# Deeper lookahead for the expert pipeline, with per-tile weight-column tables in place of packed expert words and a thinned set of semaphore waits

A Trainium2 kernel in raw Bass, reviewed for correctness before it was run.

## The reference

~~~python
import numpy as np
import jax
import jax.numpy as jnp
def _softmax(x, axis=-1):
    return jax.nn.softmax(x, axis=axis)
def _gelu(x):
    return jax.nn.gelu(x, approximate=True)
def _silu(x):
    return jax.nn.silu(x)
def _sigmoid(x):
    return jax.nn.sigmoid(x)
def _layernorm(x, axis=-1, eps=1e-05):
    m = jnp.mean(x, axis=axis, keepdims=True)
    v = jnp.var(x, axis=axis, keepdims=True)
    return (x - m) / jnp.sqrt(v + eps)
def _scatter_add(tgt, idx, src, axis=0):
    return tgt.at[idx].add(src)
def _segment_sum(src, seg, n):
    return jax.ops.segment_sum(src, seg, n)
kernel_name = 'mk_sandwich_d1_jaxref_r8_4f4f7a'
def setup_inputs(seed: int=0):
    np.random.seed(seed)
    _w = jnp.asarray
    def _L0_attn_setup():
        import jax, jax.numpy as jnp
        import numpy as np
        B, S, D = (4, 128, 128)
        H, M = (16, 64)
        HD = D // H
        key = jax.random.key(seed)
        ks = jax.random.split(key, 8)
        return {'query': jax.random.normal(ks[0], (B, S, D), dtype=jnp.float32), 'w_qkv': jax.random.normal(ks[1], (3 * D, D), dtype=jnp.float32) * D ** (-0.5), 'b_qkv': jax.random.normal(ks[2], (3 * D,), dtype=jnp.float32) * 0.02, 'w_out': jax.random.normal(ks[3], (D, D), dtype=jnp.float32) * D ** (-0.5), 'b_out': jax.random.normal(ks[4], (D,), dtype=jnp.float32) * 0.02, 'freq_q': jax.random.normal(ks[5], (H, M, HD), dtype=jnp.float32), 'freq_k': jax.random.normal(ks[6], (H, M, HD), dtype=jnp.float32), 'freq_v': jax.random.normal(ks[7], (H, M, HD), dtype=jnp.float32)}
    _L0_attn_in = _L0_attn_setup()
    def _L0_ffn_setup():
        import jax, jax.numpy as jnp
        import numpy as np
        B, S, H, F, E, K = (2, 128, 128, 256, 8, 2)
        key = jax.random.key(seed)
        ks = jax.random.split(key, 5)
        scale_h = 1.0 / np.sqrt(H)
        scale_f = 1.0 / np.sqrt(F)
        return {'inputs': jax.random.normal(ks[0], (B, S, H), dtype=jnp.float32), 'router_w': jax.random.normal(ks[1], (H, E), dtype=jnp.float32) * scale_h, 'w1': jax.random.normal(ks[2], (E, H, F), dtype=jnp.float32) * scale_h, 'w3': jax.random.normal(ks[3], (E, H, F), dtype=jnp.float32) * scale_h, 'w2': jax.random.normal(ks[4], (E, F, H), dtype=jnp.float32) * scale_f}
    _L0_ffn_in = _L0_ffn_setup()
    _d = {'L0_attn_query': _L0_attn_in['query'], 'L0_attn_w_qkv': _L0_attn_in['w_qkv'], 'L0_attn_b_qkv': _L0_attn_in['b_qkv'], 'L0_attn_w_out': _L0_attn_in['w_out'], 'L0_attn_b_out': _L0_attn_in['b_out'], 'L0_attn_freq_q': _L0_attn_in['freq_q'], 'L0_attn_freq_k': _L0_attn_in['freq_k'], 'L0_attn_freq_v': _L0_attn_in['freq_v'], 'L0_ffn_router_w': _L0_ffn_in['router_w'], 'L0_ffn_w1': _L0_ffn_in['w1'], 'L0_ffn_w3': _L0_ffn_in['w3'], 'L0_ffn_w2': _L0_ffn_in['w2']}
    _x0 = _d['L0_attn_query']
    _d['L0_attn_query'] = jax.random.normal(jax.random.fold_in(jax.random.key(seed), 1), (8, 512, 128), dtype=_x0.dtype)
    del _x0
    return _d
def reference(L0_attn_query, L0_attn_w_qkv, L0_attn_b_qkv, L0_attn_w_out, L0_attn_b_out, L0_attn_freq_q, L0_attn_freq_k, L0_attn_freq_v, L0_ffn_router_w, L0_ffn_w1, L0_ffn_w3, L0_ffn_w2):
    def _L0_attn_ref(query, w_qkv, b_qkv, w_out, b_out, freq_q, freq_k, freq_v):
        import jax, jax.numpy as jnp
        import numpy as np
        B, S, D = (4, 128, 128)
        H, M = (16, 64)
        HD = D // H
        b, s, d = query.shape
        h, m, hd = freq_q.shape
        fft_base = jnp.fft.fft(jnp.eye(s, dtype=jnp.float32)).astype(jnp.complex64)
        qkv = query @ w_qkv.T + b_qkv
        q, k, v = jnp.split(qkv, 3, axis=-1)
        def heads(x):
            return x.reshape(b, s, h, hd).transpose(0, 2, 1, 3)
        q, k, v = (heads(q), heads(k), heads(v))
        def to_freq(x):
            xc = x.astype(jnp.complex64)
            return jnp.einsum('bhsd,fs->bhfd', xc, jnp.conj(fft_base))
        def filt(xf, w):
            xt = xf[:, :, :m] * w.astype(jnp.complex64)[None]
            return jnp.pad(xt, ((0, 0), (0, 0), (0, s - m), (0, 0)))
        q_fft = filt(to_freq(q), freq_q)
        k_fft = filt(to_freq(k), freq_k)
        v_fft = filt(to_freq(v), freq_v)
        scores = jnp.sum(jnp.real(q_fft * jnp.conj(k_fft)), axis=-1, keepdims=True)
        attn = jax.nn.softmax(scores, axis=2)
        out_fft = attn.astype(jnp.complex64) * v_fft
        out = jnp.real(jnp.einsum('bhfd,fs->bhsd', out_fft, fft_base))
        out = out.transpose(0, 2, 1, 3).reshape(b, s, d)
        return out @ w_out.T + b_out
    def _L0_ffn_ref(inputs, router_w, w1, w3, w2):
        import jax, jax.numpy as jnp
        import numpy as np
        B, S, H, F, E, K = (2, 128, 128, 256, 8, 2)
        b, s, h = inputs.shape
        x = inputs.reshape(-1, h)
        logits = x @ router_w
        top_vals, top_idx = jax.lax.top_k(logits, K)
        importance = jax.nn.softmax(top_vals.astype(jnp.float32), axis=-1).astype(x.dtype)
        one_hot = top_idx[..., None] == jnp.arange(E)[None, None, :]
        combine = jnp.sum(jnp.where(one_hot, importance[..., None], 0.0), axis=1)
        gate = jax.nn.silu(jnp.einsum('th,ehf->etf', x, w1))
        up = jnp.einsum('th,ehf->etf', x, w3)
        expert_out = jnp.einsum('etf,efh->eth', gate * up, w2)
        out = jnp.einsum('te,eth->th', combine, expert_out)
        return out.reshape(b, s, h)
    x = L0_attn_query
    x = x + _layernorm(_L0_attn_ref(_layernorm(x, axis=-1), L0_attn_w_qkv, L0_attn_b_qkv, L0_attn_w_out, L0_attn_b_out, L0_attn_freq_q, L0_attn_freq_k, L0_attn_freq_v), axis=-1)
    x = x + _layernorm(_L0_ffn_ref(_layernorm(x, axis=-1), L0_ffn_router_w, L0_ffn_w1, L0_ffn_w3, L0_ffn_w2), axis=-1)
    return x
_drawn_inputs = setup_inputs
def setup_inputs(seed=0):
    import zlib
    import numpy as np
    out = dict(_drawn_inputs(seed))
    spreads = {}
    factors = {'L0_attn_b_out': 3.857}
    for name, (base, spread) in spreads.items():
        noise = np.random.default_rng([zlib.crc32(name.encode()), seed]).standard_normal(out[name].shape)
        drawn = base * np.exp(spread * noise) if base else spread * noise
        out[name] = jnp.asarray(drawn.astype(out[name].dtype))
    for name, factor in factors.items():
        out[name] = (out[name] * factor).astype(out[name].dtype)
    return out
~~~

## The kernel before

This version passed the check below.

Parts that the change does not touch are left out, as marked.

~~~python
from contextlib import ExitStack
import numpy as np
import concourse.bass as bass
from concourse import mybir
ALU = mybir.AluOpType
ACT = mybir.ActivationFunctionType
AX = mybir.AxisListType
F32 = mybir.dt.float32
F32R = mybir.dt.float32r
BF16 = mybir.dt.bfloat16
I32 = mybir.dt.int32
P = 128
B, S, D = 8, 512, 128
H, M, HD = 16, 64, 8
E, F = 8, 256
FC = F // P
EPS = 1e-5
CUT = float(S - M)
TS = S // P
SEQS = 2
NG = B // SEQS
TG = TS * SEQS
NT = NG * TG
STEP = 6
ET = 24
TURNS = NG * ET // STEP
TPG = ET // STEP
WORD = 3
NW = ET // WORD
SLOTS = ET * P
HALF = STEP // 2
ZLAG = TPG + 1
NLAG = ZLAG + TPG
ZT = TG // TPG
BIG = 3.0e38
assert SEQS * TS * P * 2 // P + E - 1 <= ET and ET % STEP == 0 and STEP % 2 == 0
def at_least(eng, sem, n):
    if isinstance(n, int) and n <= 0:
        return
    eng.wait_ge(sem, n)
def build(nc, x_in, wqkv_in, bqkv_in, wout_in, bout_in, fq_in, fk_in, fv_in, rw_in, w13_in, w2_in,
          ftab_in, ginv_in, ident_in, tri_in, rows_in, out):
    with ExitStack() as ctx:
        ctx.enter_context(nc.allow_low_precision(reason="sums of small whole numbers, kept as integers"))
        def sb(name, shape, dt=F32):
            return ctx.enter_context(nc.sbuf_tensor(name, shape, dt))
        def bank(name):
            return ctx.enter_context(nc.psum_tensor(name, [P, 512], F32))
        def sem(name):
            return ctx.enter_context(nc.semaphore(name))
        ftab = sb("ftab", [P, TS, P])
        ginv = sb("ginv", [P, S])
        ident = sb("ident", [P, P])
        tri_f = sb("tri_f", [P, P])
        tri = sb("tri", [P, P], BF16)
        ones = sb("ones", [P, P], BF16)
        fold = sb("fold", [P, M])
        rows = sb("rows", [P, 8 + 64 + 2 * NW * WORD * 7])
        e_down = rows[:, 0:8]
        t_keep = rows[:, 8:72]
        j_row = rows[:, 72:72 + ET * 7]
        j_pow = rows[:, 72 + ET * 7:72 + 2 * ET * 7]
        eps = sb("eps", [P, 1])
        wqkv = sb("wqkv", [P, 3 * D])
        bqkv = sb("bqkv", [P, 3 * D])
        wout = sb("wout", [P, D])
        bout = sb("bout", [P, D])
        fq = sb("fq", [P, D])
        fk = sb("fk", [P, D])
        fv = sb("fv", [P, D])
        fqk = sb("fqk", [P, D])
        rw = sb("rw", [P, E])
        w13 = sb("w13", [P, E * 2 * F])
        w13h = sb("w13h", [P, E * 2 * F], F32R)
        w13l = sb("w13l", [P, E * 2 * F], F32R)
        w2 = sb("w2", [P, FC, E * D])
        zero = sb("zero", [P, ET * P])
        x = sb("x", [P, NT, D])
        shift2 = sb("shift2", [P, NT])
        st1 = sb("st1", [P, TG, 6])
        mean1 = sb("mean1", [P, TG])
        dif1 = sb("dif1", [P, TG])
        m2_1 = sb("m2_1", [P, TG])
        sq1 = sb("sq1", [P, TG])
        var1 = sb("var1", [P, TG])
# ... lines 86 to 95 left out
        NH = SEQS * H
# ... lines 97 to 144 left out
        pos2 = sb("pos2", [P, E, TG])
        up = sb("up", [P, E], I32)
        tiles = sb("tiles", [P, E], I32)
        cum = sb("cum", [P, E])
        base = sb("base", [P, E])
        slot = sb("slot", [P, E, TG])
        pick1 = sb("pick1", [P, TG, E])
        pick2 = sb("pick2", [P, TG, E])
        slots = sb("slots", [P, NG, 2, TG], I32)
        before = sb("before", [1, ET * 7])
        before2 = sb("before2", [1, ET * 7])
        words = sb("words", [1, NG * NW], I32)
        xe = sb("xe", [P, STEP, D])
        xh = sb("xh", [P, 2, P], F32R)
        xl = sb("xl", [P, 2, P], F32R)
        gate = sb("gate", [P, 2, F])
        hid = sb("hid", [P, 2, F])
        hidt = sb("hidt", [P, 2, F])
        ye = sb("ye", [P, STEP, D])
        ya = sb("ya", [P, 2 * TG, D])
        yb = sb("yb", [P, 2 * TG, D])
# ... lines 166 to 179 left out
        xg = [nc.dram_tensor(f"xg{g}", [SLOTS, D], F32, kind="Internal").ap() for g in range(NG)]
        yg = [nc.dram_tensor(f"yg{g}", [SLOTS, D], F32, kind="Internal").ap() for g in range(NG)]
# ... lines 182 to 236 left out
        s_rows = sem("rows_copied")
        s_xn2p = sem("xn2_turned")
        s_xn2t = sem("xn2t_copied")
        s_lg = sem("logits_done")
        s_top = sem("top2_steps")
        s_cnt = sem("counts_ready")
        s_pfx = sem("prefix_done")
        s_rt = sem("route_steps")
        s_slots = sem("slots_ready")
        s_words = sem("words_ready")
        s_scat = sem("rows_scattered")
        s_gap = sem("gaps_ready")
        s_e2 = sem("gap_exp")
        s_wt = sem("weights_of_pairs")
        s_xeA = sem("rows_loaded_a")
        s_xeB = sem("rows_loaded_b")
        s_xt = sem("tile_turned")
        s_xh = sem("tile_high")
        s_xl = sem("tile_low")
        s_gu = sem("gate_up_done")
        s_silu = sem("silu_done")
        s_h = sem("hidden_ready")
        s_ht = sem("hidden_turned")
        s_hc = sem("hidden_copied")
        s_dn = sem("down_done")
        s_ye = sem("tile_out")
        s_stA = sem("tiles_stored_a")
# ... lines 264 to 279 left out
        N_ATT, N_EXP = 13, 2
        TOP, RT = 11, 11
        block = ctx.enter_context(nc.Block())
        @block.sync
        def _(sp):
            for g in range(NG):
                at_least(sp, s_x, 16 * g)
                sp.dma_start(x[:, g * TG:(g + 1) * TG, :], x_dram[g]).then_inc(s_x, 16)
                if g == 0:
                    sp.dma_start(w13[:], w13_in).then_inc(s_we, 16)
                    sp.dma_start(w2[:], w2_in).then_inc(s_we, 16)
            sp.wait_ge(s_zero, 1)
            for g in range(NG):
                sp.dma_start(xg[g].rearrange("(p j) d -> p (j d)", p=P), zero[:]).then_inc(s_xgz, 16)
            def tiles_of(dram, turn, half):
                g, r = turn // TPG, (turn % TPG * STEP + half * HALF) * P
                return dram[g][r:r + HALF * P, :].rearrange("(j p) d -> p j d", p=P)
            def load(turn, half):
                if turn % TPG == 0:
                    sp.wait_ge(s_scat, 16 * 2 * TG * (turn // TPG + 1))
                at_least(sp, s_xt, STEP * (turn - 1) + HALF * (half + 1))
                sp.dma_start(xe[:, half * HALF:(half + 1) * HALF, :], tiles_of(xg, turn, half)).then_inc(
                    (s_xeA, s_xeB)[half], 16)
            def store(turn, half):
                sp.wait_ge(s_ye, STEP * turn + HALF * (half + 1))
                sp.dma_start(tiles_of(yg, turn, half), ye[:, half * HALF:(half + 1) * HALF, :]).then_inc(
                    (s_stA, s_stB)[half], 16)
            def store_out(k):
                sp.wait_ge(s_out, (k + 1) * TG // 2)
                sp.dma_start(out_dram[k], x[:, k * TG // 2:(k + 1) * TG // 2, :]).then_inc(s_stored, 16)
            stored = 0
            load(0, 0)
# ... lines 312 to 324 left out
            while stored < 2 * NG:
                store_out(stored)
                stored += 1
            sp.wait_ge(s_stored, 16 * 2 * NG)
        @block.gpsimd
        def _(pool):
            nc.gpsimd.memset(zero[:], 0.0).then_inc(s_zero, 1)
            nc.gpsimd.memset(half[:], -0.5).then_inc(s_halves, 1)
            pool.wait_ge(s_xgz, 16 * NG)
            for g in range(NG):
                pool.wait_ge(s_xn2, TG * (g + 1))
# ... lines 336 to 344 left out
            for g in range(NG):
                pool.wait_ge(s_stA, 16 * TPG * (g + 1))
                pool.wait_ge(s_stB, 16 * TPG * (g + 1))
                for t in range(TG):
                    k = g * TG + t
# ... lines 350 to 361 left out
        def _(act):
            for dst, src in ((ftab[:], ftab_in.rearrange("(t p) f -> p t f", p=P)), (wqkv[:], wqkv_in),
                             (bqkv[:], bqkv_in), (fq[:], fq_in), (fk[:], fk_in), (fv[:], fv_in),
                             (ident[:], ident_in), (ginv[:], ginv_in), (wout[:], wout_in), (bout[:], bout_in),
                             (rw[:], rw_in), (tri_f[:], tri_in), (rows[:], rows_in)):
                act.dma_start(dst, src).then_inc(s_wa, 16)
            act.wait_ge(s_const, 1)
            act.sem_inc(s_rows, 1)
            def step(f, b):
                if b is not None:
                    act.wait_ge(s_oftp, b + 1)
                    nc.scalar.activation(oft[:], pb[4][:, 0:SEQS * P], ACT.Copy).then_inc(s_oft, 1)
                if f is not None:
                    act.wait_ge(s_var1, f + 1)
                    nc.scalar.activation(sd1[:], var1[:], ACT.Sqrt, bias=eps[:], scale=1.0 / D).then_inc(s_sd1, 1)
                    act.wait_ge(s_nm1, f + 1)
                    for t in range(TG):
                        nc.scalar.activation(xn[:, t, :], x[:, bass.ds(f * TG + t, 1), :].rearrange("p a d -> p (a d)"),
                                             ACT.Identity, bias=nm1[:, t:t + 1], scale=r1[:, t:t + 1]).then_inc(s_xn, 1)
                if b is not None:
                    act.wait_ge(s_var2, b + 1)
                    nc.scalar.activation(sd2[:], var2[:], ACT.Sqrt, bias=eps[:], scale=1.0 / D).then_inc(s_sd2, 1)
                if f is not None:
                    act.wait_ge(s_dft, f + 1)
                    nc.scalar.activation(xft[:], pb[0][:, 0:SEQS * P], ACT.Copy).then_inc(s_xft, 1)
                if b is not None:
                    act.wait_ge(s_var3, b + 1)
                    nc.scalar.activation(sd3[:], var3[:], ACT.Sqrt, bias=eps[:], scale=1.0 / D).then_inc(s_sd3, 1)
                    act.wait_ge(s_nm3, b + 1)
                    act.wait_ge(s_rows, b + 1)
                    for t in range(TG):
                        nc.scalar.activation(xn2[:, t, :], x[:, bass.ds(b * TG + t, 1), :].rearrange("p a d -> p (a d)"),
                                             ACT.Identity, bias=nm3[:, t:t + 1], scale=r3[:, t:t + 1]).then_inc(s_xn2, 1)
                    for q in range(SEQS):
                        act.wait_ge(s_xn2p, SEQS * b + q + 1)
                        nc.scalar.activation(xn2t[:, q, :], pb[5 + q][:], ACT.Copy).then_inc(s_xn2t, 1)
                if f is not None:
                    act.wait_ge(s_nmx, f + 1)
                    nc.scalar.activation(ex[:], pb[3][0:NH, 0:M], ACT.Exp, bias=nmx[:], accum_out=exs[:]).then_inc(s_ex, 1)
                    nc.scalar.activation(ex0[:], nmx[:], ACT.Exp).then_inc(s_ex, 1)
            step(0, None)
            with act.Fori(0, NG - 1) as i:
                step(i + 1, i)
            step(None, NG - 1)
            act.wait_ge(s_gap, NG)
            nc.scalar.activation(e2[:], gap[:], ACT.Exp, scale=-1.0).then_inc(s_e2, 1)
            def high(j, k):
                act.wait_ge(s_xt, j + 1)
                at_least(act, s_gu, j - 1)
                nc.scalar.activation(xh[:, k % 2, :], pb[k % 2][:, 0:P], ACT.Copy).then_inc(s_xh, 1)
            def silu(j, k):
                act.wait_ge(s_gu, j + 1)
                at_least(act, s_h, j - 1)
                nc.scalar.activation(gate[:, k % 2, :], pb[2 + k % 2][:, 0:F], ACT.Silu).then_inc(s_silu, 1)
            def tile_step(j, k, turn, last=False):
                act.wait_ge(s_ht, j + 1)
                at_least(act, s_dn, j - 1)
                nc.scalar.activation(hidt[:, k % 2, :], pb[4 + k % 2][:, 0:F], ACT.Copy).then_inc(s_hc, 1)
                if not (last and k + 2 >= STEP):
                    silu(j + 2, k + 2)
                if not (last and k + 3 >= STEP):
                    high(j + 3, k + 3)
                act.wait_ge(s_dn, j + 1)
                at_least(act, s_stA if k < HALF else s_stB, 16 * turn)
                nc.scalar.activation(ye[:, k, :], pb[6 + k % 2][:, 0:D], ACT.Copy).then_inc(s_ye, 1)
            high(0, 0)
            high(1, 1)
            silu(0, 0)
            high(2, 2)
            silu(1, 1)
            for k in range(STEP):
                tile_step(k, k, 0)
            with act.Fori(1, TURNS - 1) as turn:
                for k in range(STEP):
                    tile_step(turn * STEP + k, k, turn)
            for k in range(STEP):
                tile_step((TURNS - 1) * STEP + k, k, TURNS - 1, last=True)
        @block.vector
        def _(dve):
            V = nc.vector
# ... lines 442 to 444 left out
            V.tensor_copy(tri[:], tri_f[:]).then_inc(s_const, 1)
            V.tensor_tensor(fold[:, :], ident[:, 0:M], ident[:, M:2 * M], ALU.add).then_inc(s_const, 1)
            V.tensor_tensor(fqk[:], fq[:], fk[:], ALU.mult).then_inc(s_fqk, 1)
            V.tensor_scalar(bqkv[:], bqkv[:], float(S), None, ALU.mult).then_inc(s_fqk, 1)
            dve.wait_ge(s_const, 4)
            dve.wait_ge(s_fqk, 2)
            def wide(v, n):
                return v.unsqueeze(2).broadcast_to([v.shape[0], v.shape[1], n])
            def every(v, n):
                return v.unsqueeze(1).broadcast_to([v.shape[0], n, v.shape[1]])
            def row(buf, k):
# ... lines 456 to 459 left out
            def moments(st, mean, dif, m2, sq, var_, s_half, s_sq, s_var_, n):
                V.tensor_tensor(mean, st[:, :, 1], st[:, :, 4], ALU.add).then_inc(s_half, 1)
                V.tensor_tensor(dif, st[:, :, 1], st[:, :, 4], ALU.subtract).then_inc(s_half, 1)
                V.tensor_tensor(m2, st[:, :, 2], st[:, :, 5], ALU.add).then_inc(s_half, 1)
                dve.wait_ge(s_half, 3 * n)
                V.scalar_tensor_tensor(sq, dif, D / 4.0, dif, ALU.mult, ALU.mult).then_inc(s_sq, 1)
                dve.wait_ge(s_sq, n)
                V.tensor_tensor(var_, sq, m2, ALU.add).then_inc(s_var_, 1)
            def step(f, b):
                if b is not None:
                    dve.wait_ge(s_zp, b + 1)
                    V.tensor_tensor(zs[:], pb[4][:, SEQS * P:2 * SEQS * P].rearrange("p (s d) -> p s d", d=D),
                                    every(bout[:], SEQS), ALU.add).then_inc(s_zs, 1)
                if f is not None:
                    hold(s_x, 16 * (f + 1))
# ... lines 475 to 491 left out
                if b is not None:
# ... lines 493 to 497 left out
                    for t in range(TG):
                        V.scalar_tensor_tensor(row(x, b * TG + t), pb[5 + t // TS][:, t % TS * P:(t % TS + 1) * P],
                                               r2[:, t:t + 1], row(x, b * TG + t), ALU.mult, ALU.add).then_inc(s_x1, 1)
                    hold(s_x1, TG * (b + 1))
                    for t in range(TG):
# ... lines 503 to 505 left out
                if f is not None:
                    for q in range(SEQS):
                        dve.wait_ge(s_qkvp, SEQS * f + q + 1)
                        V.tensor_tensor(qkv[:, q, :], pb[1 + q][:, 0:3 * D], bqkv[:], ALU.add).then_inc(s_qkv, 1)
                if b is not None:
                    dve.wait_ge(s_sd3, b + 1)
# ... lines 512 to 518 left out
                if f is not None:
                    dve.wait_ge(s_prod, f + 1)
                    V.tensor_tensor(prodw[:], prod[:], every(fqk[:], SEQS), ALU.mult).then_inc(s_prodw, 1)
                    V.tensor_tensor(vw[:], qkv[:, :, 2 * D:3 * D], every(fv[:], SEQS), ALU.mult).then_inc(s_vw, 1)
                    dve.wait_ge(s_prodw, f + 1)
                    V.tensor_reduce(red[:], prodw[:].rearrange("p s (h e) -> p (s h) e", e=HD), AX.X,
                                    ALU.add).then_inc(s_red, 1)
                    dve.wait_ge(s_sc, f + 1)
                    V.tensor_reduce(mx[:], pb[3][0:NH, 0:M], AX.X, ALU.max).then_inc(s_mx, 1)
                    dve.wait_ge(s_mx, f + 1)
                    V.tensor_scalar(nmx[:], mx[:], 0.0, -1.0, ALU.max, ALU.mult).then_inc(s_nmx, 1)
                if b is not None:
                    top2(b)
                if f is not None:
                    dve.wait_ge(s_ex, 2 * (f + 1))
                    V.scalar_tensor_tensor(tot[:], ex0[:], CUT, exs[:], ALU.mult, ALU.add).then_inc(s_tot, 1)
                    dve.wait_ge(s_tot, f + 1)
                    V.reciprocal(rtot[:], tot[:]).then_inc(s_rtot, 1)
                    dve.wait_ge(s_rtot, f + 1)
                    V.tensor_scalar(attn[:], every(ex[:], 2), rtot[:, 0:1], None, ALU.mult).then_inc(s_attn, 1)
                if b is not None:
                    counts(b)
# ... lines 541 to 551 left out
            def top2(b):
                dve.wait_ge(s_lg, b + 1)
                n = [TOP * b]
                def then(ins):
                    ins.then_inc(s_top, 1)
                    n[0] = n[0] + 1
# ... lines 558 to 568 left out
                then(V.tensor_tensor(oh2[:], every(e_down, TG), wide(i2[:], E), ALU.is_equal))
                V.tensor_tensor(gap[:, bass.ds(b * TG, TG)], m1[:], m2[:], ALU.subtract).then_inc(s_gap, 1)
            def counts(b):
                V.tensor_tensor(cnt[:].rearrange("p e t -> p t e"), oh1[:], oh2[:], ALU.add).then_inc(s_cnt, 1)
            def route(b):
                n = [RT * b]
                def then(ins):
                    ins.then_inc(s_rt, 1)
                    n[0] = n[0] + 1
                    dve.wait_ge(s_rt, n[0])
                dve.wait_ge(s_pfx, b + 1)
                then(V.tensor_tensor_scan(inc[:].rearrange("p e t -> p (e t)"), t_keep, totals, 0.0, ALU.mult, ALU.add))
                then(V.tensor_scalar(up[:], inc[:, :, TG - 1], float(P - 1), None, ALU.add))
                then(V.tensor_scalar(tiles[:], up[:], 7, None, ALU.arith_shift_right))
                then(V.tensor_tensor_scan(cum[:], ones[:, 0:E], tiles[:], 0.0, ALU.mult, ALU.add))
                then(V.tensor_tensor(base[:], cum[:], tiles[:], ALU.subtract))
                then(V.tensor_tensor(pos[:], inc[:], totals.rearrange("p (e t) -> p e t", t=TG), ALU.subtract))
                then(V.tensor_tensor(pos2[:], pos[:], prefix, ALU.add))
                then(V.scalar_tensor_tensor(slot[:], wide(base[:], TG), float(P), pos2[:], ALU.mult, ALU.add))
                by_tile = slot[:].rearrange("p e t -> p t e")
                then(V.tensor_tensor(pick1[:], oh1[:], by_tile, ALU.mult))
                V.tensor_reduce(slots[:, bass.ds(b, 1), 0, :].rearrange("p a t -> p (a t)"), pick1[:], AX.X,
                                ALU.add).then_inc(s_slots, 1)
                then(V.tensor_tensor(pick2[:], oh2[:], by_tile, ALU.mult))
                V.tensor_reduce(slots[:, bass.ds(b, 1), 1, :].rearrange("p a t -> p (a t)"), pick2[:], AX.X,
                                ALU.add).then_inc(s_slots, 1)
                then(V.tensor_tensor(before[:].rearrange("p (j e) -> p j e", e=7), every(cum[0:1, 0:7], ET),
                                     j_row[0:1].rearrange("p (j e) -> p j e", e=7), ALU.is_le))
                V.tensor_tensor(before2[:], before[:], j_pow[0:1], ALU.mult).then_inc(s_words, 1)
                dve.wait_ge(s_words, 2 * b + 1)
                V.tensor_reduce(words[:, bass.ds(b * NW, NW)], before2[:].rearrange("p (w j) -> p w j", j=WORD * 7),
                                AX.X, ALU.add).then_inc(s_words, 1)
            step(0, None)
            dve.wait_ge(s_we, 16 * N_EXP)
            V.tensor_copy(w13h[:], w13[:]).then_inc(s_w13, 1)
            dve.wait_ge(s_w13, 1)
            V.tensor_tensor(w13l[:], w13[:], w13h[:].bitcast(F32), ALU.subtract).then_inc(s_w13, 1)
            with dve.Fori(0, NG - 1) as i:
                step(i + 1, i)
            step(None, NG - 1)
            dve.wait_ge(s_e2, 1)
            V.tensor_scalar(e2p[:], e2[:], 1.0, None, ALU.add).then_inc(s_wt, 1)
            dve.wait_ge(s_wt, 1)
            V.reciprocal(wt1[:], e2p[:]).then_inc(s_wt, 1)
            dve.wait_ge(s_wt, 2)
            V.tensor_tensor(wt2[:], wt1[:], e2[:], ALU.mult).then_inc(s_wt, 1)
            dve.wait_ge(s_wt, 3)
            def low(j, k):
                dve.wait_ge(s_xh, j + 1)
                V.tensor_tensor(xl[:, k % 2, :], pb[k % 2][:, 0:P], xh[:, k % 2, :].bitcast(F32),
                                ALU.subtract).then_inc(s_xl, 1)
            def hidden(j, k):
                dve.wait_ge(s_silu, j + 1)
                at_least(dve, s_ht, j - 1)
                V.tensor_tensor(hid[:, k % 2, :], pb[2 + k % 2][:, F:2 * F], gate[:, k % 2, :],
                                ALU.mult).then_inc(s_h, 1)
            def tile_step(j, k, last=False):
                if not (last and k + 2 >= STEP):
                    hidden(j + 2, k + 2)
                if not (last and k + 3 >= STEP):
                    low(j + 3, k + 3)
            def pair_sum(k, slot_, odd, later=None):
                dve.wait_ge(s_gat[odd], (k >> 1) * 32 + 32)
                V.tensor_scalar(row(za, slot_), row(ya, slot_), wt1[:, bass.ds(k, 1)], None, ALU.mult).then_inc(s_za, 1)
                dve.wait_ge(s_za, k + 1)
                V.scalar_tensor_tensor(row(za, slot_), row(yb, slot_), wt2[:, bass.ds(k, 1)], row(za, slot_),
                                       ALU.mult, ALU.add).then_inc(s_z, 1)
                hold(s_z, k + 1)
                V.bn_stats(row(stz, k), row(za, slot_)).then_inc(s_stz, 1)
            def variances(g):
# ... lines 639 to 642 left out
                dve.wait_ge(s_sumz, g + 1)
                V.tensor_scalar(var[:, part], varz[:, part], 1.0 / D, EPS, ALU.mult, ALU.add).then_inc(s_var, 1)
            def shifts(g):
                part = slice(g * TG, (g + 1) * TG)
# ... lines 647 to 649 left out
                dve.wait_ge(s_cz, 2 * g + 1)
                V.tensor_tensor(shift[:, part], cz[:, part], shift2[:, part], ALU.add).then_inc(s_cz, 1)
                dve.wait_ge(s_cz, 2 * g + 2)
            def final(k, slot_):
                V.scalar_tensor_tensor(row(zn, k), row(za, slot_), rz[:, bass.ds(k, 1)], row(x, k), ALU.mult,
                                       ALU.add).then_inc(s_zn, 1)
                dve.wait_ge(s_zn, k + 1)
                V.tensor_scalar(row(x, k), row(zn, k), shift[:, bass.ds(k, 1)], None, ALU.add).then_inc(s_out, 1)
            def wrap(k):
                return k % (2 * TG) if isinstance(k, int) else k & (2 * TG - 1)
            def turn_of(turn, sums, finals, last=False):
                for k in range(STEP):
                    tile_step(turn * STEP + k, k, last)
                    if k % 3 == 1 and sums:
                        kk = (turn - ZLAG) * ZT + k // 3
                        pair_sum(kk, wrap(kk), k // 3)
                    if k % 3 == 2 and finals:
                        kk = (turn - NLAG) * ZT + k // 3
                        final(kk, wrap(kk))
            low(0, 0)
            low(1, 1)
            hidden(0, 0)
            low(2, 2)
            hidden(1, 1)
            turn_of(0, False, False)
            with dve.Fori(1, ZLAG) as turn:
                turn_of(turn, False, False)
            with dve.Fori(ZLAG, NLAG) as turn:
                turn_of(turn, True, False)
            variances(0)
            for g in range(1, NG):
                first = NLAG + (g - 1) * TPG
                if first >= TURNS:
                    break
                end = min(first + TPG, TURNS - 1)
                turn_of(first, True, False)
                shifts(g - 1)
                for h in range(ZT):
                    final((first - NLAG) * ZT + h, wrap((first - NLAG) * ZT + h))
                with dve.Fori(first + 1, end) as turn:
                    turn_of(turn, True, True)
                if end < first + TPG:
# ... lines 692 to 708 left out
        def _(pe):
            T = nc.tensor
            pe.wait_ge(s_wa, 16 * N_ATT)
            pe.wait_ge(s_const, 4)
            def step(f, b):
                if b is not None:
                    pe.wait_ge(s_of, b + 1)
                    for q in range(SEQS):
                        ins = T.transpose(pb[4][:, q * P:(q + 1) * P], of[:, q, :], ident[:])
                    ins.then_inc(s_oftp, 1)
                    pe.wait_ge(s_oft, b + 1)
                    for q in range(SEQS):
                        ins = T.matmul(pb[4][:, (SEQS + q) * P:(SEQS + q + 1) * P], oft[:, q, :], wout[:],
                                       start=True, stop=True)
                    ins.then_inc(s_zp, 1)
                if b is not None:
                    pe.wait_ge(s_zs, b + 1)
                    for q in range(SEQS):
                        for t in range(TS):
# ... lines 728 to 730 left out
                if f is not None:
                    pe.wait_ge(s_xn, TG * (f + 1))
                    for q in range(SEQS):
                        for t in range(TS):
# ... lines 735 to 737 left out
                if f is not None:
                    pe.wait_ge(s_xft, f + 1)
                    for q in range(SEQS):
                        T.matmul(pb[1 + q][:, 0:3 * D], xft[:, q, :], wqkv[:], start=True, stop=True).then_inc(s_qkvp, 1)
                    pe.wait_ge(s_red, f + 1)
                    T.matmul(pb[3][0:NH, 0:M], red[:], fold[:], start=True, stop=True).then_inc(s_sc, 1)
                if b is not None:
                    pe.wait_ge(s_xn2, TG * (b + 1))
                    for q in range(SEQS):
                        for t in range(TS):
                            ins = T.transpose(pb[5 + q][:, t * P:(t + 1) * P], xn2[:, q * TS + t, :], ident[:])
                        ins.then_inc(s_xn2p, 1)
                    pe.wait_ge(s_xn2t, SEQS * (b + 1))
                    for t in range(TG):
                        ins = T.matmul(pb[7][:, t * E:(t + 1) * E], xn2t[:, t // TS, t % TS * P:(t % TS + 1) * P], rw[:],
                                       start=True, stop=True)
                    ins.then_inc(s_lg, 1)
                if f is not None:
                    pe.wait_ge(s_attn, f + 1)
                    T.matmul(pb[3][:, M:M + NH], attn[:].rearrange("h a m -> h (a m)"), ident[0:NH, 0:NH],
                             start=True, stop=True).then_inc(s_at, 1)
                if b is not None:
                    pe.wait_ge(s_cnt, b + 1)
                    flat = cnt[:].rearrange("p e t -> p (e t)")
                    T.matmul(pb[7][:, 64:128], tri[:], flat, start=True, stop=True)
                    T.matmul(pb[7][:, 128:192], ones[:], flat, start=True, stop=True).then_inc(s_pfx, 1)
            step(0, None)
            with pe.Fori(0, NG - 1) as i:
                step(i + 1, i)
            step(None, NG - 1)
            pe.wait_ge(s_words, 2 * NG)
            pe.wait_ge(s_slots, 2 * NG)
            pe.wait_ge(s_w13, 2)
            pe.wait_ge(s_we, 16 * N_EXP)
            def turned(j, k, turn):
                pe.wait_ge(s_xeA if k % STEP < HALF else s_xeB, 16 * (turn + 1))
                at_least(pe, s_xl, j - 1)
                T.transpose(pb[k % 2][:, 0:P], xe[:, k % STEP, :], ident[:]).then_inc(s_xt, 1)
            def experts_of(turn):
                out = []
                for h in range(2):
                    w = pe.value_load(words[0:1, bass.ds(turn * 2 + h, 1)], min_val=0, max_val=511)
                    out += [w & 7, (w >> 3) & 7, (w >> 6) & 7]
                return out
            def gate_up(j, k, e):
                pe.wait_ge(s_xl, j + 1)
                at_least(pe, s_h, j - 1)
                out_, c = pb[2 + k % 2][:], k % 2
                hi, lo = w13h[:, bass.ds(e * 2 * F, 2 * F)], w13l[:, bass.ds(e * 2 * F, 2 * F)]
                T.matmul(out_, xh[:, c, :], hi, start=True, stop=False)
                T.matmul(out_, xh[:, c, :], lo, start=False, stop=False)
                T.matmul(out_, xl[:, c, :], hi, start=False, stop=True).then_inc(s_gu, 1)
            def tile_step(j, k, turn, exp, nxt, last=False):
                pe.wait_ge(s_h, j + 1)
                at_least(pe, s_hc, j - 1)
                for c in range(FC):
                    ins = T.transpose(pb[4 + k % 2][:, c * P:(c + 1) * P], hid[:, k % 2, c * P:(c + 1) * P], ident[:])
                ins.then_inc(s_ht, 1)
                if not (last and k + 2 >= STEP):
                    gate_up(j + 2, k + 2, exp[k + 2] if k + 2 < STEP else nxt[k + 2 - STEP])
                if not (last and k + 3 >= STEP):
                    turned(j + 3, k + 3, turn + (k + 3) // STEP)
                pe.wait_ge(s_hc, j + 1)
                at_least(pe, s_ye, j - 1)
                for c in range(FC):
                    ins = T.matmul(pb[6 + k % 2][:, 0:D], hidt[:, k % 2, c * P:(c + 1) * P],
                                   w2[:, c, bass.ds(exp[k] * D, D)], start=(c == 0), stop=(c == FC - 1))
                ins.then_inc(s_dn, 1)
            exp = experts_of(0)
            turned(0, 0, 0)
            turned(1, 1, 0)
            gate_up(0, 0, exp[0])
            turned(2, 2, 0)
            gate_up(1, 1, exp[1])
            nxt = experts_of(1)
            for k in range(STEP):
                tile_step(k, k, 0, exp, nxt)
            with pe.Fori(1, TURNS - 1) as turn:
                exp = experts_of(turn)
                nxt = experts_of(turn + 1)
                for k in range(STEP):
                    tile_step(turn * STEP + k, k, turn, exp, nxt)
            exp = experts_of(TURNS - 1)
            for k in range(STEP):
                tile_step((TURNS - 1) * STEP + k, k, TURNS - 1, exp, None, last=True)
def kernel(L0_attn_query, L0_attn_w_qkv, L0_attn_b_qkv, L0_attn_w_out, L0_attn_b_out, L0_attn_freq_q,
           L0_attn_freq_k, L0_attn_freq_v, L0_ffn_router_w, L0_ffn_w1, L0_ffn_w3, L0_ffn_w2):
    import concourse.bacc as bacc
    from concourse.bass_utils import run_bass_kernel_spmd
    f32 = np.float32
    def both_halves(w):
        w = np.transpose(np.asarray(w), (1, 0, 2)).reshape(M, D)
        return np.concatenate([w, w], axis=0)
    def first_row(b):
        b = np.asarray(b)
        return np.concatenate([b[None], np.zeros((P - 1, b.shape[0]), b.dtype)], axis=0)
    angle = 2 * np.pi * (np.outer(np.arange(S), np.arange(M)) % S) / S
    ftab = np.concatenate([np.cos(angle), np.sin(angle)], axis=1).astype(f32)
    rows = np.concatenate([
        8 - np.arange(E),
        np.tile((np.arange(TG) > 0).astype(f32), E),
        np.repeat(np.arange(ET), 7),
        np.repeat(8.0 ** (np.arange(ET) % WORD), 7)]).astype(f32)
    w1, w3, w2 = (np.asarray(w) for w in (L0_ffn_w1, L0_ffn_w3, L0_ffn_w2))
    arrays = {
        "query": np.asarray(L0_attn_query).reshape(B * S, D),
        "w_qkv": np.asarray(L0_attn_w_qkv).T,
        "b_qkv": first_row(L0_attn_b_qkv),
        "w_out": np.asarray(L0_attn_w_out).T,
        "b_out": first_row(L0_attn_b_out),
        "freq_q": both_halves(L0_attn_freq_q),
        "freq_k": both_halves(L0_attn_freq_k),
        "freq_v": both_halves(L0_attn_freq_v),
        "router_w": np.asarray(L0_ffn_router_w),
        "w13": np.concatenate([w1, w3], axis=2).transpose(1, 0, 2).reshape(D, E * 2 * F),
        "w2": w2.reshape(E, FC, P, D).transpose(2, 1, 0, 3).reshape(P, FC, E * D),
        "dft": ftab,
        "dft_t": ftab.T,
        "ident": np.eye(P, dtype=f32),
        "tri": np.triu(np.ones((P, P), f32), 1),
        "rows": np.tile(rows[None], (P, 1)),
    }
    nc = bacc.Bacc("TRN2", target_bir_lowering=False, num_devices=1)
    ins, args = {}, []
    for name, a in arrays.items():
        ins[f"in_{name}"] = np.ascontiguousarray(a)
        args.append(nc.dram_tensor(f"in_{name}", a.shape, mybir.dt.from_np(a.dtype), kind="ExternalInput").ap())
    out = nc.dram_tensor("out_x", (B * S, D), F32, kind="ExternalOutput").ap()
    build(nc, *args, out)
    r = run_bass_kernel_spmd(nc, [ins], core_ids=[0])
    return r.results[0]["out_x"].reshape(B, S, D)
~~~

## The change

The expert phase runs its PE, ScalarE and VectorE stages one tile further ahead, so that every engine has independent work between dependent stages. The DVE now stores each tile's weight column offset (expert × 512) directly in rows of eight per turn. PE then fills its registers with one multi-register load instead of unpacking three experts from a word, and `w2` is padded to the same 512-column pitch so one offset serves all weights. Waits that the new program order already implies are dropped, which shortens the instruction streams.

~~~diff
--- before.py
+++ after.py
@@ -24,10 +24,10 @@
 STEP = 6
 ET = 24
 TURNS = NG * ET // STEP
 TPG = ET // STEP
-WORD = 3
-NW = ET // WORD
+ROW = 8
+AHEAD = 3
 SLOTS = ET * P
 HALF = STEP // 2
 ZLAG = TPG + 1
 NLAG = ZLAG + TPG
@@ -54,13 +54,12 @@
         tri_f = sb("tri_f", [P, P])
         tri = sb("tri", [P, P], BF16)
         ones = sb("ones", [P, P], BF16)
         fold = sb("fold", [P, M])
-        rows = sb("rows", [P, 8 + 64 + 2 * NW * WORD * 7])
+        rows = sb("rows", [P, 8 + 64 + TPG * ROW * 7])
         e_down = rows[:, 0:8]
         t_keep = rows[:, 8:72]
-        j_row = rows[:, 72:72 + ET * 7]
-        j_pow = rows[:, 72 + ET * 7:72 + 2 * ET * 7]
+        j_row = rows[:, 72:72 + TPG * ROW * 7]
         eps = sb("eps", [P, 1])
         wqkv = sb("wqkv", [P, 3 * D])
         bqkv = sb("bqkv", [P, 3 * D])
         wout = sb("wout", [P, D])
@@ -72,9 +71,9 @@
         rw = sb("rw", [P, E])
         w13 = sb("w13", [P, E * 2 * F])
         w13h = sb("w13h", [P, E * 2 * F], F32R)
         w13l = sb("w13l", [P, E * 2 * F], F32R)
-        w2 = sb("w2", [P, FC, E * D])
+        w2 = sb("w2", [P, E * 2 * F])
         zero = sb("zero", [P, ET * P])
         x = sb("x", [P, NT, D])
         shift2 = sb("shift2", [P, NT])
         st1 = sb("st1", [P, TG, 6])
@@ -150,11 +149,11 @@
         slot = sb("slot", [P, E, TG])
         pick1 = sb("pick1", [P, TG, E])
         pick2 = sb("pick2", [P, TG, E])
         slots = sb("slots", [P, NG, 2, TG], I32)
-        before = sb("before", [1, ET * 7])
-        before2 = sb("before2", [1, ET * 7])
-        words = sb("words", [1, NG * NW], I32)
+        before = sb("before", [1, TPG * ROW * 7])
+        expert = sb("expert", [1, TPG * ROW])
+        columns = sb("columns", [1, TURNS * ROW], I32)
         xe = sb("xe", [P, STEP, D])
         xh = sb("xh", [P, 2, P], F32R)
         xl = sb("xl", [P, 2, P], F32R)
         gate = sb("gate", [P, 2, F])
@@ -242,9 +241,9 @@
         s_cnt = sem("counts_ready")
         s_pfx = sem("prefix_done")
         s_rt = sem("route_steps")
         s_slots = sem("slots_ready")
-        s_words = sem("words_ready")
+        s_cols = sem("columns_ready")
         s_scat = sem("rows_scattered")
         s_gap = sem("gaps_ready")
         s_e2 = sem("gap_exp")
         s_wt = sem("weights_of_pairs")
@@ -286,9 +285,10 @@
                 at_least(sp, s_x, 16 * g)
                 sp.dma_start(x[:, g * TG:(g + 1) * TG, :], x_dram[g]).then_inc(s_x, 16)
                 if g == 0:
                     sp.dma_start(w13[:], w13_in).then_inc(s_we, 16)
-                    sp.dma_start(w2[:], w2_in).then_inc(s_we, 16)
+                    sp.dma_start(w2[:].rearrange("p (e n) -> p e n", n=2 * F)[:, :, 0:FC * D],
+                                 w2_in.rearrange("p (e n) -> p e n", n=FC * D)).then_inc(s_we, 16)
             sp.wait_ge(s_zero, 1)
             for g in range(NG):
                 sp.dma_start(xg[g].rearrange("(p j) d -> p (j d)", p=P), zero[:]).then_inc(s_xgz, 16)
             def tiles_of(dram, turn, half):
@@ -406,30 +406,38 @@
             act.wait_ge(s_gap, NG)
             nc.scalar.activation(e2[:], gap[:], ACT.Exp, scale=-1.0).then_inc(s_e2, 1)
             def high(j, k):
                 act.wait_ge(s_xt, j + 1)
-                at_least(act, s_gu, j - 1)
                 nc.scalar.activation(xh[:, k % 2, :], pb[k % 2][:, 0:P], ACT.Copy).then_inc(s_xh, 1)
             def silu(j, k):
                 act.wait_ge(s_gu, j + 1)
-                at_least(act, s_h, j - 1)
                 nc.scalar.activation(gate[:, k % 2, :], pb[2 + k % 2][:, 0:F], ACT.Silu).then_inc(s_silu, 1)
+            def hidden_out(j, k):
+                act.wait_ge(s_ht, j + 1)
+                nc.scalar.activation(hidt[:, k % 2, :], pb[4 + k % 2][:, 0:F], ACT.Copy).then_inc(s_hc, 1)
+            def tile_out(j, k, turn):
+                act.wait_ge(s_dn, j + 1)
+                if k == 0:
+                    at_least(act, s_stA, 16 * turn)
+                if k == HALF:
+                    at_least(act, s_stB, 16 * turn)
+                nc.scalar.activation(ye[:, k, :], pb[6 + k % 2][:, 0:D], ACT.Copy).then_inc(s_ye, 1)
             def tile_step(j, k, turn, last=False):
-                act.wait_ge(s_ht, j + 1)
-                at_least(act, s_dn, j - 1)
-                nc.scalar.activation(hidt[:, k % 2, :], pb[4 + k % 2][:, 0:F], ACT.Copy).then_inc(s_hc, 1)
-                if not (last and k + 2 >= STEP):
-                    silu(j + 2, k + 2)
-                if not (last and k + 3 >= STEP):
-                    high(j + 3, k + 3)
-                act.wait_ge(s_dn, j + 1)
-                at_least(act, s_stA if k < HALF else s_stB, 16 * turn)
-                nc.scalar.activation(ye[:, k, :], pb[6 + k % 2][:, 0:D], ACT.Copy).then_inc(s_ye, 1)
+                if not (last and k + 1 >= STEP):
+                    hidden_out(j + 1, k + 1)
+                if not (last and k + AHEAD >= STEP):
+                    silu(j + AHEAD, k + AHEAD)
+                if not (last and k + AHEAD + 1 >= STEP):
+                    high(j + AHEAD + 1, k + AHEAD + 1)
+                tile_out(j, k, turn)
             high(0, 0)
             high(1, 1)
             silu(0, 0)
             high(2, 2)
             silu(1, 1)
+            high(3, 3)
+            hidden_out(0, 0)
+            silu(2, 2)
             for k in range(STEP):
                 tile_step(k, k, 0)
             with act.Fori(1, TURNS - 1) as turn:
                 for k in range(STEP):
@@ -591,14 +599,14 @@
                                 ALU.add).then_inc(s_slots, 1)
                 then(V.tensor_tensor(pick2[:], oh2[:], by_tile, ALU.mult))
                 V.tensor_reduce(slots[:, bass.ds(b, 1), 1, :].rearrange("p a t -> p (a t)"), pick2[:], AX.X,
                                 ALU.add).then_inc(s_slots, 1)
-                then(V.tensor_tensor(before[:].rearrange("p (j e) -> p j e", e=7), every(cum[0:1, 0:7], ET),
+                then(V.tensor_tensor(before[:].rearrange("p (j e) -> p j e", e=7), every(cum[0:1, 0:7], TPG * ROW),
                                      j_row[0:1].rearrange("p (j e) -> p j e", e=7), ALU.is_le))
-                V.tensor_tensor(before2[:], before[:], j_pow[0:1], ALU.mult).then_inc(s_words, 1)
-                dve.wait_ge(s_words, 2 * b + 1)
-                V.tensor_reduce(words[:, bass.ds(b * NW, NW)], before2[:].rearrange("p (w j) -> p w j", j=WORD * 7),
-                                AX.X, ALU.add).then_inc(s_words, 1)
+                V.tensor_reduce(expert[:], before[:].rearrange("p (j e) -> p j e", e=7), AX.X, ALU.add).then_inc(s_cols, 1)
+                dve.wait_ge(s_cols, 2 * b + 1)
+                V.tensor_scalar(columns[:, bass.ds(b * TPG * ROW, TPG * ROW)], expert[:], float(2 * F), None,
+                                ALU.mult).then_inc(s_cols, 1)
             step(0, None)
             dve.wait_ge(s_we, 16 * N_EXP)
             V.tensor_copy(w13h[:], w13[:]).then_inc(s_w13, 1)
             dve.wait_ge(s_w13, 1)
@@ -618,16 +626,15 @@
                 V.tensor_tensor(xl[:, k % 2, :], pb[k % 2][:, 0:P], xh[:, k % 2, :].bitcast(F32),
                                 ALU.subtract).then_inc(s_xl, 1)
             def hidden(j, k):
                 dve.wait_ge(s_silu, j + 1)
-                at_least(dve, s_ht, j - 1)
                 V.tensor_tensor(hid[:, k % 2, :], pb[2 + k % 2][:, F:2 * F], gate[:, k % 2, :],
                                 ALU.mult).then_inc(s_h, 1)
             def tile_step(j, k, last=False):
-                if not (last and k + 2 >= STEP):
-                    hidden(j + 2, k + 2)
-                if not (last and k + 3 >= STEP):
-                    low(j + 3, k + 3)
+                if not (last and k + AHEAD >= STEP):
+                    hidden(j + AHEAD, k + AHEAD)
+                if not (last and k + AHEAD + 1 >= STEP):
+                    low(j + AHEAD + 1, k + AHEAD + 1)
             def pair_sum(k, slot_, odd, later=None):
                 dve.wait_ge(s_gat[odd], (k >> 1) * 32 + 32)
                 V.tensor_scalar(row(za, slot_), row(ya, slot_), wt1[:, bass.ds(k, 1)], None, ALU.mult).then_inc(s_za, 1)
                 dve.wait_ge(s_za, k + 1)
@@ -670,8 +677,10 @@
             low(1, 1)
             hidden(0, 0)
             low(2, 2)
             hidden(1, 1)
+            low(3, 3)
+            hidden(2, 2)
             turn_of(0, False, False)
             with dve.Fori(1, ZLAG) as turn:
                 turn_of(turn, False, False)
             with dve.Fori(ZLAG, NLAG) as turn:
@@ -764,63 +773,67 @@
             step(0, None)
             with pe.Fori(0, NG - 1) as i:
                 step(i + 1, i)
             step(None, NG - 1)
-            pe.wait_ge(s_words, 2 * NG)
+            pe.wait_ge(s_cols, 2 * NG)
             pe.wait_ge(s_slots, 2 * NG)
             pe.wait_ge(s_w13, 2)
             pe.wait_ge(s_we, 16 * N_EXP)
             def turned(j, k, turn):
-                pe.wait_ge(s_xeA if k % STEP < HALF else s_xeB, 16 * (turn + 1))
-                at_least(pe, s_xl, j - 1)
+                if k % STEP == 0:
+                    pe.wait_ge(s_xeA, 16 * (turn + 1))
+                if k % STEP == HALF:
+                    pe.wait_ge(s_xeB, 16 * (turn + 1))
                 T.transpose(pb[k % 2][:, 0:P], xe[:, k % STEP, :], ident[:]).then_inc(s_xt, 1)
-            def experts_of(turn):
-                out = []
-                for h in range(2):
-                    w = pe.value_load(words[0:1, bass.ds(turn * 2 + h, 1)], min_val=0, max_val=511)
-                    out += [w & 7, (w >> 3) & 7, (w >> 6) & 7]
-                return out
-            def gate_up(j, k, e):
+            cols = [pe.alloc_register(f"columns_{k}") for k in range(STEP + AHEAD)]
+            def experts_of(turn, n, first=0):
+                pe.load(cols[first:first + n], columns[0:1, bass.ds(turn * ROW, n)])
+                return [pe.snap(r, min_val=0, max_val=(E - 1) * 2 * F) for r in cols[first:first + n]]
+            def gate_up(j, k, col):
                 pe.wait_ge(s_xl, j + 1)
-                at_least(pe, s_h, j - 1)
                 out_, c = pb[2 + k % 2][:], k % 2
-                hi, lo = w13h[:, bass.ds(e * 2 * F, 2 * F)], w13l[:, bass.ds(e * 2 * F, 2 * F)]
+                hi, lo = w13h[:, bass.ds(col, 2 * F)], w13l[:, bass.ds(col, 2 * F)]
                 T.matmul(out_, xh[:, c, :], hi, start=True, stop=False)
                 T.matmul(out_, xh[:, c, :], lo, start=False, stop=False)
                 T.matmul(out_, xl[:, c, :], hi, start=False, stop=True).then_inc(s_gu, 1)
-            def tile_step(j, k, turn, exp, nxt, last=False):
+            def hidden_turned(j, k):
                 pe.wait_ge(s_h, j + 1)
-                at_least(pe, s_hc, j - 1)
                 for c in range(FC):
                     ins = T.transpose(pb[4 + k % 2][:, c * P:(c + 1) * P], hid[:, k % 2, c * P:(c + 1) * P], ident[:])
                 ins.then_inc(s_ht, 1)
-                if not (last and k + 2 >= STEP):
-                    gate_up(j + 2, k + 2, exp[k + 2] if k + 2 < STEP else nxt[k + 2 - STEP])
-                if not (last and k + 3 >= STEP):
-                    turned(j + 3, k + 3, turn + (k + 3) // STEP)
+            def down(j, k, col):
                 pe.wait_ge(s_hc, j + 1)
-                at_least(pe, s_ye, j - 1)
                 for c in range(FC):
                     ins = T.matmul(pb[6 + k % 2][:, 0:D], hidt[:, k % 2, c * P:(c + 1) * P],
-                                   w2[:, c, bass.ds(exp[k] * D, D)], start=(c == 0), stop=(c == FC - 1))
+                                   w2[:, bass.ds(col + c * D, D)], start=(c == 0), stop=(c == FC - 1))
                 ins.then_inc(s_dn, 1)
-            exp = experts_of(0)
+            def tile_step(j, k, turn, exp, last=False):
+                if not (last and k + 1 >= STEP):
+                    hidden_turned(j + 1, k + 1)
+                if not (last and k + AHEAD >= STEP):
+                    gate_up(j + AHEAD, k + AHEAD, exp[k + AHEAD])
+                if not (last and k + AHEAD + 1 >= STEP):
+                    turned(j + AHEAD + 1, k + AHEAD + 1, turn + (k + AHEAD + 1) // STEP)
+                down(j, k, exp[k])
+            exp = experts_of(0, STEP)
             turned(0, 0, 0)
             turned(1, 1, 0)
             gate_up(0, 0, exp[0])
             turned(2, 2, 0)
             gate_up(1, 1, exp[1])
-            nxt = experts_of(1)
+            turned(3, 3, 0)
+            hidden_turned(0, 0)
+            gate_up(2, 2, exp[2])
+            exp += experts_of(1, AHEAD, STEP)
             for k in range(STEP):
-                tile_step(k, k, 0, exp, nxt)
+                tile_step(k, k, 0, exp)
             with pe.Fori(1, TURNS - 1) as turn:
-                exp = experts_of(turn)
-                nxt = experts_of(turn + 1)
+                exp = experts_of(turn, STEP) + experts_of(turn + 1, AHEAD, STEP)
                 for k in range(STEP):
-                    tile_step(turn * STEP + k, k, turn, exp, nxt)
-            exp = experts_of(TURNS - 1)
+                    tile_step(turn * STEP + k, k, turn, exp)
+            exp = experts_of(TURNS - 1, STEP)
             for k in range(STEP):
-                tile_step((TURNS - 1) * STEP + k, k, TURNS - 1, exp, None, last=True)
+                tile_step((TURNS - 1) * STEP + k, k, TURNS - 1, exp, last=True)
 def kernel(L0_attn_query, L0_attn_w_qkv, L0_attn_b_qkv, L0_attn_w_out, L0_attn_b_out, L0_attn_freq_q,
            L0_attn_freq_k, L0_attn_freq_v, L0_ffn_router_w, L0_ffn_w1, L0_ffn_w3, L0_ffn_w2):
     import concourse.bacc as bacc
     from concourse.bass_utils import run_bass_kernel_spmd
@@ -835,10 +848,9 @@
     ftab = np.concatenate([np.cos(angle), np.sin(angle)], axis=1).astype(f32)
     rows = np.concatenate([
         8 - np.arange(E),
         np.tile((np.arange(TG) > 0).astype(f32), E),
-        np.repeat(np.arange(ET), 7),
-        np.repeat(8.0 ** (np.arange(ET) % WORD), 7)]).astype(f32)
+        np.repeat((np.arange(TPG)[:, None] * STEP + np.arange(ROW)).ravel(), 7)]).astype(f32)
     w1, w3, w2 = (np.asarray(w) for w in (L0_ffn_w1, L0_ffn_w3, L0_ffn_w2))
     arrays = {
         "query": np.asarray(L0_attn_query).reshape(B * S, D),
         "w_qkv": np.asarray(L0_attn_w_qkv).T,
@@ -849,9 +861,9 @@
         "freq_k": both_halves(L0_attn_freq_k),
         "freq_v": both_halves(L0_attn_freq_v),
         "router_w": np.asarray(L0_ffn_router_w),
         "w13": np.concatenate([w1, w3], axis=2).transpose(1, 0, 2).reshape(D, E * 2 * F),
-        "w2": w2.reshape(E, FC, P, D).transpose(2, 1, 0, 3).reshape(P, FC, E * D),
+        "w2": w2.reshape(E, FC, P, D).transpose(2, 0, 1, 3).reshape(P, E * FC * D),
         "dft": ftab,
         "dft_t": ftab.T,
         "ident": np.eye(P, dtype=f32),
         "tri": np.triu(np.ones((P, P), f32), 1),
~~~

## The check

The check is the build for the chip, then a run in the instruction-level simulator with its race detector on. The run must end, and the outputs must be finite and agree with the reference within bounds. The ways it can end:

A. it passes
B. a data race: two accesses to the same memory (SBUF, PSUM or DRAM) that nothing orders, a PSUM bank conflict among them
C. a semaphore race: a wait that different increments can meet, or an increment or clear that is not ordered with a wait and can change what the wait sees
D. deadlock or hang: instructions wait on each other for ever, whether the build finds the cycle, the simulator stops, or the run times out
E. NaN or inf turns up in an output or on the way
F. wrong values: finite, but they differ from the reference by more than the check allows
G. a read of memory that was never written or still holds another tile's data, or an access out of bounds
H. the build refuses the kernel: no space, an operand or instruction that the hardware rules do not allow, or a check of the builder such as low-precision accumulation
I. the chip stops the program with an error

## The review, before the run

Write T, G, H, D for PE's `turned`, `gate_up`, `hidden_turned`, `down`; hi, s, ho, to for ACT's `high`, `silu`, `hidden_out`, `tile_out`; lo, h for the DVE's `low`, `hidden`.

Program orders:
- PE: T0 T1 G0 T2 G1 T3 H0 G2, then per tile H(j+1) G(j+3) T(j+4) D(j).
- ACT: hi0 hi1 s0 hi2 s1 hi3 ho0 s2, then ho(j+1) s(j+3) hi(j+4) to(j).
- DVE: lo0 lo1 h0 lo2 h1 lo3 h2, then h(j+3) lo(j+4).

**Removed waits, highest risk**
- `pb[j%2]`: T(j) follows G(j-1), which waits `s_xl` ≥ j, so lo(j-2) and hi(j-2) are done. T2 and T3 follow G0 and G1. Safe.
- `xh`, `xl`: hi(j) waits for T(j), which follows G(j-2) on PE. lo(j) waits for hi(j). Safe.
- `pb[2+j%2]`, `gate`: G(j) follows H(j-2), which waits `s_h` ≥ j-1. G2 follows H0. s(j) waits for G(j). Safe.
- `hid`: h(j) waits s(j), which waits G(j), which follows H(j-2). Safe.
- `pb[4+j%2]`, `hidt`: H(j) follows D(j-2), which waits `s_hc` ≥ j-1. ho(j) waits for H(j). Safe.
- `pb[6+j%2]`: D(j) no longer waits `s_ye`. It waits `s_hc` ≥ j+1, so ho(j) is done, and to(j-2) stands just before ho(j) on ACT. This rests on ACT finishing in order. The Trainium skill's PSUM page calls the ScalarE queue strict FIFO and has matmuls complete in program order. The old code already relied on the latter by incrementing only on the last of several PE instructions.
- `ye`: waiting for the store at k = 0 and k = HALF covers the two tiles after each, since ACT runs in order.
- `xe`: T waits `s_xeA` at k%6 = 0 and `s_xeB` at k%6 = 3. T3 in the prologue waits `s_xeB` ≥ 16, T6 waits 32 and T9 waits 32. The reloads still wait on `s_xt`.

**Deadlock**
- The three compute streams drain. D(j) needs ho(j) from ACT's previous step, and G(j+3) needs lo(j+3) from the DVE's previous step.
- The sync queue deserves the least trust, because its loop is not shown. T6 now precedes D2, and T9 precedes D5. A `store(turn, half)` placed ahead of `load(turn + 1, half)` would therefore block for ever, although it worked at the old depth.
- Apart from the wait on `s_scat` at a group's first turn, `load` waits only on `s_xt`, so it is ready well before the matching store. A load-first order is the natural one and stays safe.

**Counts**
- Each tile gets each stage once. The last turn issues T4–T5, G3–G5, H1–H5 and D0–D5; the earlier ones came from turn 14.
- `exp` has 9 entries and the highest index is `exp[8]`. The last turn uses at most `exp[5]`.
- `route` still has 11 `then` calls, so `RT` holds.
- `s_cols` rises by 2 per group, and PE waits for 2·NG = 8.

**Indices and layout**
- `columns` index b·32 + r·8 + i equals turn·8 + i. The host row holds r·6 + i, up to 25. Seven comparisons cap the expert at 7, so the offset is at most 3584.
- `bass.ds(col, 2 * F)` ends at 4096. `col + c * D` reaches 3712, plus 128 columns.
- The host `w2` is [P, E, FC, D], and the DMA places 256 columns at a 512 pitch. The gaps are never read.
- `rows` is 72 + 224 = 296 wide on both sides.
- `expert` is fp32, and its multiples of 512 convert to int32 exactly. The read of it is held by `dve.wait_ge(s_cols, 2 * b + 1)`.

**Space and builder**
- `w2` grows by 8 KiB per partition. The visible tensors plus guesses for the hidden ones come to about 190 KiB, against the roughly 208 KiB the Trainium skill's SBUF page gives as usable.
- `pe.load` into a list of registers, then `snap`, is new here. Each register is reloaded only after the last use of its previous value: `cols[0:6]` for this turn, `cols[6:9]` for the next.

**Numerics**
- The arithmetic per tile is unchanged.

Chances: A 74%, B 7%, C 1%, D 9%, E 0.5%, F 2%, G 1%, H 5%, I 0.5%.

Forecast: A.

## The result

The version passed the check.

## Why

The change removes direct waits and leans on chains through other engines. The run shows the chains hold; the code shows which link carries each. Write T, G, H, D for PE's `turned`, `gate_up`, `hidden_turned`, `down`.

**Gate/up bank `pb[2 + k % 2]`, `gate` and `hid`.** The old G(j) waited for `s_h` ≥ j-1 itself. Now `tile_step` issues `hidden_turned(j + 1, k + 1)` before `gate_up(j + AHEAD, k + AHEAD, exp[k + AHEAD])`, so G(j) stands just after H(j-2). H(j-2) does `pe.wait_ge(s_h, j + 1)` with its own index, which means `s_h` ≥ j-1. The DVE has then read the bank and `gate` for tile j-2. The silu of tile j waits for G(j), and the DVE's next write of `hid` waits for that silu. Swapping those two PE lines, or raising `AHEAD` to 4 with the prologues extended to match, would put G(j) before H(j-2) on PE. The bank has a second cover: G(j) waits `s_xl` ≥ j+1, and on the DVE `low` of tile j stands after `hidden` of tile j-2. `hid` has one too at this depth: on ScalarE the silu of tile j stands after `hidden_out` of tile j-2, which waits for H(j-2). At `AHEAD` 4 that silu would stand before `hidden_out` of tile j-2, so the DVE could write `hid` for tile j before H(j-2) has read it (not run).

**Down bank `pb[6 + k % 2]`.** The wait on `s_ye` is gone. D(j) waits `pe.wait_ge(s_hc, j + 1)`. On ScalarE, `hidden_out` of tile j is the first instruction of the step after the one that ends with `tile_out` of tile j-2. That count therefore implies the bank was read. Moving `hidden_out` one step earlier would put it before that `tile_out` and remove the implication (not run).

**Turned bank `pb[k % 2]`, `xh`, `xl`.** From tile 4 on, T(j) follows G(j-1), whose `pe.wait_ge(s_xl, j + 1)` means `s_xl` ≥ j; T2 and T3 follow G0 and G1, which wait for `s_xl` ≥ 1 and 2. Tile j-2 has then been read by both ScalarE and VectorE. Because T(j) also follows G(j-2) on PE, the next writes of `xh` and `xl` are held.

**`hidt` and `pb[4 + k % 2]`.** H(j) follows D(j-2). D(j-2) waited `s_hc` ≥ j-1, and it is the last reader of the `hidt` half that tile j refills.

**Thinned DMA waits.** T waits for a half only at its first tile, and the other two tiles follow on the same engine. ScalarE does the same for `s_stA` and `s_stB`. The reload of `xe` still waits on `s_xt`.

**Sync queue.** In PE's step for tile 2, T6 precedes D2. T6 waits for `load(1, 0)`; `store(0, 0)` waits for `s_ye` ≥ 3, which needs D2. If that store stood before that load in the sync queue, PE and sync would wait on each other for ever. At the old depth T6 came after D2, so the order did not matter. The sync loop's lines are left out; that the run ended shows the order works.

**Tables.** Row r, place i holds tile r·6 + i. `columns` has 16·8 entries, and the largest load ends inside it. Seven comparisons cap the expert at 7, so the offset is at most 3584, and 3584 + 512 = 4096, the width of the weights. `w2` is 4096 wide with 256 columns filled per expert. `down` reads only those: `col + c * D` plus 128 stays inside the first 256. Had `w2` been packed at 256 columns per expert, experts 4 to 7 would have addressed past its 2048 columns. `cols[0:6]` serves this turn and `cols[6:9]` the first three tiles of the next. The last turn reaches no further than `exp[5]`.

**Not settled.** A pass does not say which orderings have slack, and nothing shown gives the speed. The left-out parts of the sync loop and of the allocations are known only through the result.

## On a chip

The down bank's ordering rests on ScalarE finishing `tile_out` before the later `hidden_out` signals; the Trainium skill's PSUM page calls that queue strict FIFO, which supports it, and warns that a collision on one bank and quadrant raises an error on the chip. The list form of `pe.load`, which fills six or three of the nine registers at a time, rests on nothing shown beyond the simulator pass, and nothing shown gives the time the change saves.

## The review in hindsight

The forecast was right. The deciding step was replacing each deleted wait with a named chain, above all "It waits `s_hc` ≥ j+1, so ho(j) is done, and to(j-2) stands just before ho(j) on ACT". Writing out all three engines' orders first made those chains checkable.

The review put the least trust in the sync queue, and worked out why the new depth is sensitive there: T6 before D2, T9 before D5. "A load-first order is the natural one" was a guess about left-out lines. The review had said that the loop is not shown, and gave deadlock 9%, which is fair.

For `pb[2 + k % 2]` and `hid` it stated the chain through H(j-2), which rests on the order of the two calls inside `tile_step`. It did not name the second chains, through `low` on the DVE and `hidden_out` on ScalarE. The space estimate used guesses for hidden tensors and was labelled so.

## What to carry to other kernels

When a change deletes waits because program order implies them, write each engine's instruction order with tile indices. For every double-buffered PSUM bank and SBUF buffer, find the retained wait that implies the deleted count. Then check the lookahead depth against that order, since one more tile or two swapped calls can remove the implication. When a pipeline is deepened, also recheck any in-order DMA queue for a store placed before a load that the earlier-issued stage now needs.
